# A change to a kernel

A Trainium2 kernel in Tile. Each change is traced through the code before it is run; then its result is given, and at the end why.

## The inputs

The reference program's inputs, by name, type and shape:

~~~text
x: float32 [8, 512, 256]
ctx_1024: float32 [8, 512, 256]
mask_1x1xSxS2_ik0: int32 [1, 1, 512, 512]
g_xattn: float32 [1]
g_ffn: float32 [1]
L0_xattn_wq: float32 [256, 256]
L0_xattn_bq: float32 [256]
L0_xattn_wk: float32 [256, 256]
L0_xattn_bk: float32 [256]
L0_xattn_wv: float32 [256, 256]
L0_xattn_bv: float32 [256]
L0_xattn_wo: float32 [256, 256]
L0_xattn_bo: float32 [256]
L0_ffn_router_w: float32 [256, 8]
L0_ffn_router_b: float32 [8]
L0_ffn_expert_up: float32 [8, 1024, 256]
L0_ffn_expert_down: float32 [8, 256, 1024]
~~~

## The kernel

This version passes the check below. Parts that the changes do not touch are left out, as marked.

~~~python
from collections import deque
from contextlib import ExitStack
import concourse.bass as bass
import concourse.tile as tile
from concourse import mybir
from concourse.ap import dram_disjoint_views
from concourse.masks import make_identity
from concourse._compat import with_exitstack
F32 = mybir.dt.float32
I32 = mybir.dt.int32
U32 = mybir.dt.uint32
BF16 = mybir.dt.bfloat16
AF = mybir.ActivationFunctionType
ALU = mybir.AluOpType
AX = mybir.AxisListType
PSUM = bass.MemoryType.PSUM
P = 128
B, S, D = 8, 512, 256
H, DH = 16, 16
E, FF = 8, 1024
DC = D // P
QT = S // P
FC = FF // P
EPS = 1e-5
NEG = -1e9
WINDOW = P
RSQRT_MAGIC = 1597463007.0
TOKENS = B * S
GROUP = 2 * P
PAIRS = 2 * TOKENS // GROUP
SINGLES = E
TABLE = TOKENS // GROUP
PARTS = (3, 6, B, B)
ENDS = [-(-(b * S * 2 - E * (GROUP - 1)) // GROUP) for b in PARTS[:2]] + [PAIRS]
SIZES = [ENDS[0], ENDS[1] - ENDS[0], ENDS[2] - ENDS[1], SINGLES]
OFTEN = SINGLES // 2
TABLES = E * TABLE + SIZES[2]
ENTRY = 16
FIELDS = 3
JOBS = [(k, n) for k in range(2) for n in range(SIZES[k])]
# ... lines 41 to 44 left out
MAIN = len(JOBS)
JOBS += [(3, n) for n in range(OFTEN, SINGLES)]
@with_exitstack
def flamingo_layer(ctx: ExitStack, tc: tile.TileContext, a: dict, out: bass.AP):
    nc = tc.nc
    const = ctx.enter_context(tc.tile_pool(name="const", bufs=1))
    keep = ctx.enter_context(tc.tile_pool(name="keep", bufs=1))
    def fixed(shape, name, dtype=F32):
        return const.tile(shape, dtype, tag=name, name=name)
    xs = {}
# ... lines 55 to 58 left out
    def token_rows(ap, b):
        return ap[b * S : (b + 1) * S, :].rearrange("(t p) d -> p t d", p=P)
    def load_x(b, pool=keep, queue=nc.sync):
        xs[b] = pool.tile([P, QT, D], F32, tag="x", name=f"x{b}", bufs=5 if b else 1)
        queue.dma_start(out=xs[b], in_=token_rows(a["x"], b))
    w = {}
    for n in ("wqT", "woT"):
        w[n] = fixed([P, DC, D], n)
    early = ExitStack()
    mk = early.enter_context(tc.tile_pool(name="mask", bufs=1))
    def load_mask(pool):
        t = pool.tile([P, QT, S], I32, tag="mask_i", name="mask_i")
        for i in range(QT):
            nc.sync.dma_start(out=t[:, i, :], in_=a["mask"][i * P : (i + 1) * P, :])
        return t
    mask_i = load_mask(mk)
    load_x(0, queue=nc.scalar)
# ... lines 76 to 83 left out
    tg = fixed([P, 2], "tg")
    def load_w(n):
        nc.sync.dma_start(out=w[n], in_=a[n].rearrange("(c p) d -> p c d", p=P))
    keys_i = mk.tile([P, S], I32, tag="keys_i", name="keys_i")
# ... lines 88 to 95 left out
    ones = fixed([P, P], "ones")
# ... lines 97 to 102 left out
    before = fixed([P, P], "before")
# ... lines 104 to 112 left out
    def clear_table(t):
        many = t.rearrange("p (n c) -> p n c", c=ENTRY)[:, : TABLES * GROUP // P // 11]
        nc.gpsimd.memset(many, 0)
        nc.gpsimd.memset(many[:, :, 0], TOKENS)
        nc.gpsimd.memset(many[:, :, 1], TOKENS - 1)
        n = many.shape[1]
        nc.sync.dma_start(
            out=table.rearrange("(p r n) c -> p r (n c)", p=P, n=n),
            in_=t[:, : n * ENTRY].unsqueeze(1).to_broadcast([P, TABLES * GROUP // P // n, n * ENTRY]),
        )
# ... lines 123 to 128 left out
    full_i = mk.tile([P, 2 * TABLE], I32, tag="full_i", name="full_i")
# ... lines 130 to 132 left out
    slot_i = mk.tile([P, max(SIZES)], I32, tag="slot_i", name="slot_i")
    nc.gpsimd.iota(slot_i, pattern=[[1, max(SIZES)]], base=0, channel_multiplier=0)
    slot = fixed([P, max(SIZES)], "slot")
    nc.gpsimd.tensor_copy(slot, slot_i)
    ones_b = mk.tile([P, P], BF16, tag="ones_b", name="ones_b")
# ... lines 138 to 141 left out
    filled = keep.tile([P, E], F32, tag="filled", name="filled")
    nc.vector.tensor_scalar(filled, iota, float(TOKENS), None, ALU.mult)
    half = fixed([P, 2], "half")
    ident_v = ident.rearrange("p (g r i) -> p g r i", r=2, i=DH)
    for r in range(2):
        tc.keep_in_program_order(nc.vector.tensor_reduce(half[:, r : r + 1], ident_v[:, :, r, :], AX.XY, ALU.add))
    tops = [fixed([P, QT, 2 * (P + DH)], f"tops{c}") for c in range(DC)]
    for t in tops:
        nc.gpsimd.memset(t, 0.0)
    def measure(small, jobs, pin=False):
        nm = "_".join(f"{which}{b}" for b, which in jobs)
        n = len(jobs) * QT
        said = {}
        def column(name, i=0):
            return small.tile([P, 2 * QT], F32, tag=name, name=f"{name}_{nm}_{i}", bufs=3)[:, :n]
        def look(k):
            if "mv" not in said:
                said["mv"] = small.tile([P, 2 * QT, 2], F32, tag="mv", name=f"mv_{nm}", bufs=2)
            for t in range(QT):
                st = small.tile([P, 6], F32, tag="st", name=f"st_{nm}_{k}_{t}", bufs=4)
                ins = nc.vector.bn_stats(st, xs[jobs[k][0]][:, t, :])
                if t == 0 and pin:
                    tc.keep_in_program_order(ins)
                nc.vector.bn_aggr(said["mv"][:, k * QT + t, :], st)
        def settle(pin=False):
            mv = said["mv"]
            v = column("var")
            ins = nc.vector.tensor_scalar(v, mv[:, :n, 1], EPS, None, ALU.add)
            if pin:
                tc.keep_in_program_order(ins)
            y = column("rstd")
            nc.vector.tensor_scalar(y.bitcast(I32), v.bitcast(I32), -0.5, RSQRT_MAGIC, ALU.mult, ALU.add)
            for i in range(3):
                yy = column("yy", i)
                nc.vector.tensor_tensor(yy, y, y, ALU.mult)
                hv = column("hv", i)
                nc.vector.scalar_tensor_tensor(hv, yy, -0.5, v, ALU.mult, ALU.mult)
                y2 = column("rstd", i + 1) if i < 2 else column("rstd_end")
                nc.vector.scalar_tensor_tensor(y2, hv, 1.5, y, ALU.add, ALU.mult)
                y = y2
            shift = column("shift")
            nc.vector.scalar_tensor_tensor(shift, mv[:, :n, 0], -1.0, y, ALU.mult, ALU.mult)
            said["rstd"], said["shift"] = y, shift
        return said, [lambda k=k: look(k) for k in range(len(jobs))], settle
    def shared(p2, small, bank):
        def layernorms(jobs, pin=False, measured=None):
            said, looks, settle = measured or measure(small, [job[:2] for job in jobs], pin)
            def own(k):
                b, which, dst = jobs[k]
                def scale(ts):
                    if ts[0] == 0:
                        said[k] = p2.tile([P, QT, D], F32, tag="xn", name=f"xn_{which}_{b}")
                    for t in ts:
                        at = k * QT + t
                        ins = nc.scalar.activation(
                            said[k][:, t, :], xs[b][:, t, :], AF.Identity,
                            bias=said["shift"][:, at : at + 1], scale=said["rstd"][:, at : at + 1],
                        )
                        if t == ts[0] and pin:
                            tc.keep_in_program_order(ins)
                def turn(c):
                    ps = bank(f"xnT_ps_{which}_{b}_{c}")
                    for t in range(QT):
                        nc.tensor.transpose(ps[:, t * P : (t + 1) * P], said[k][:, t, c * P : (c + 1) * P], ident)
                    nc.scalar.copy((dst() if callable(dst) else dst)[:, c, :], ps)
                return (
                    lambda: said[k], [lambda ts=ts: scale(ts) for ts in ((0, 1), (2, 3))],
                    [lambda c=c: turn(c) for c in range(DC)],
                )
            return looks, settle, [own(k) for k in range(len(jobs))]
        def over_e(ap):
            return ap.unsqueeze(2).to_broadcast([P, QT, E])
        def over_t(ap):
            return ap.unsqueeze(1).to_broadcast([P, QT, E])
        def finish(b):
            x2T = p2.tile([P, DC, S], F32, tag="xnT", name=f"x2T{b}", bufs=1)
            said = {}
            def t3(name, dtype=F32):
                return small.tile([P, QT, E], dtype, tag=name, name=f"{name}{b}", bufs=2)
            def t2(name):
                return small.tile([P, QT], F32, tag=name, name=f"{name}{b}", bufs=2)
            def keep_rows(xn):
                nc.sync.dma_start(out=token_rows(rows, b), in_=xn)
            def keep_x():
                nc.sync.dma_start(out=token_rows(out, b), in_=xs[b])
            def logits():
                ps = bank(f"route_ps{b}")[:, :P]
                for dc in range(DC):
                    for t in range(QT):
                        nc.tensor.matmul(
                            ps[32 * t : 32 * t + 32, :], lhsT=rw[:, dc, :], rhs=x2T[:, dc, t * P : (t + 1) * P],
                            start=(dc == 0), stop=(dc == DC - 1),
                        )
                said["lgT"] = small.tile([P, P], F32, tag="lgT", name=f"lgT{b}", bufs=1)
                nc.scalar.copy(said["lgT"], ps)
            def route():
                ps = bank(f"lg_ps{b}")[:, :P]
                nc.tensor.transpose(ps, said["lgT"], ident)
# ... lines 240 to 260 left out
                picks = small.tile([P, QT, 2, E], F32, tag="picks", name=f"picks{b}", bufs=2)
# ... lines 262 to 268 left out
            def place():
# ... lines 270 to 274 left out
                counts = small.tile([P, 2, QT, E], F32, tag="counts", name=f"counts{b}", bufs=2)
# ... lines 276 to 281 left out
                at = small.tile([P, QT, 2], F32, tag="at", name=f"at{b}", bufs=2)
# ... lines 283 to 299 left out
            def enter(t):
                for i in range(2):
                    nc.gpsimd.indirect_dma_start(
                        out=table_parts[2 * t + i][:, :],
                        out_offset=bass.IndirectOffsetOnAxis(ap=place_i[:, t, i : i + 1], axis=0),
                        in_=entries[:, b % 2, t % QT, i, :], in_offset=None,
                    )
            places = [place] + [lambda t=t: enter(t) for t in range(b * QT, (b + 1) * QT)]
            return x2T, keep_x, keep_rows, logits, route, places
        return layernorms, finish
    load_w("wqT")
    wkv = fixed([P, DC, 2 * D], "wkv")
    for i, n in enumerate(("wkT", "wvT")):
        nc.sync.dma_start(out=wkv[:, :, i * D : (i + 1) * D], in_=a[n].rearrange("(c p) d -> p c d", p=P))
        w[n] = wkv[:, :, i * D : (i + 1) * D]
    load_w("woT")
    own = fixed([P, 1], "own")
    tc.keep_in_program_order(nc.vector.tensor_copy(own, own_i))
    keys = mk.tile([P, S], F32, tag="keys", name="keys")
    tc.keep_in_program_order(nc.vector.tensor_copy(keys, keys_i))
    ahead = mk.tile([P, 2, S], F32, tag="ahead", name="ahead")
    tc.keep_in_program_order(nc.vector.tensor_scalar(ahead[:, 0, :], keys, -1.0, float(S), ALU.mult, ALU.add))
# ... lines 322 to 329 left out
    act = mk.tile([P, S], F32, tag="act", name="act")
    first = fixed([P, 1], "first")
    window = fixed([P, 1], "window")
    window_i = fixed([P, 1], "window_i", I32)
    near_i = fixed([P, 1], "near_i", I32)
    with early, tc.tile_pool(name="ps_mask", bufs=1, space=PSUM) as ps_mask:
        def column(name, n=1):
            return mk.tile([P, n], F32, tag=name, name=name)
        def bank_0(name):
            return ps_mask.tile([P, 512], F32, tag="g", name=name, bufs=5)
        dropped = mk.tile([P, QT, S], BF16, tag="dropped", name="dropped")
        def compare(t):
            ins = nc.vector.tensor_scalar(dropped[:, t, :], mask_i[:, t, :], 0.0, None, ALU.is_equal)
            tc.keep_in_program_order(ins)
        norms_0 = measure(const, [(0, "a")], True)
        compare(0)
        compare(1)
        norms_0[1][0]()
        compare(2)
        compare(3)
        n_ps = ps_mask.tile([P, S], F32, tag="n", name="n_ps")
        for t in range(QT):
            nc.tensor.matmul(n_ps, lhsT=ones_b, rhs=dropped[:, t, :], start=(t == 0), stop=(t == QT - 1))
        nc.vector.tensor_scalar(act, n_ps, float(S), None, ALU.is_lt)
        junk = column("junk", S)
        uneven, end = column("uneven"), column("end")
        def most(src, dst):
            return nc.vector.tensor_tensor_reduce(
                junk, src, act, scale=1.0, scalar=0.0, op0=ALU.mult, op1=ALU.max, accum_out=dst
            )
        most(ahead[:, 0, :], first)
# ... lines 361 to 363 left out
        at = nc.values_load(
            window_i[0:1, 0:1], engines=(mybir.EngineType.SP,), min_val=0, max_val=S - WINDOW,
            skip_runtime_bounds_check_because="it is the lesser of the first key and S - WINDOW",
        )
        def load_window(pool, b):
            t = pool.tile([P, DC, WINDOW], F32, tag="win", name=f"win{b}", bufs=3 if b else 1)
            nc.sync.dma_start(
                out=t, in_=a["ctxT"][b].rearrange("(c p) s -> p c s", p=P)[:, :, bass.ds(at, WINDOW)]
            )
            return t
        win = load_window(mk, 0)
        for dst, src in (
            (gates[:, 0:1], a["g_xattn"].partition_broadcast(P)),
# ... lines 377 to 382 left out
        ):
            tc.keep_in_program_order(nc.sync.dma_start(out=dst, in_=src))
        norms_0[2](True)
        kept = fixed([P, 1], "kept")
        here = fixed([P, 1], "here")
        tc.keep_in_program_order(nc.vector.tensor_scalar(here, own, window, None, ALU.add))
        eq = column("eq", S)
        nc.vector.tensor_scalar(eq, keys, here, None, ALU.is_equal)
        nc.vector.tensor_tensor_reduce(eq, eq, act, scale=1.0, scalar=0.0, op0=ALU.mult, op1=ALU.max, accum_out=kept)
        diag = column("diag", P)
        nc.vector.tensor_scalar(diag, ident, kept, None, ALU.mult)
        row_ps = ps_mask.tile([P, P], F32, tag="row", name="row_ps")
        nc.tensor.matmul(row_ps, lhsT=ones, rhs=diag, start=True, stop=True)
        lead = fixed([P, 1], "lead")
        nc.vector.tensor_tensor(lead, here, first, ALU.is_equal)
        drop = column("drop", P)
        nc.vector.tensor_scalar(drop, row_ps, -1.0, 1.0, ALU.mult, ALU.add)
        pick = fixed([P, P], "pick")
        nc.vector.scalar_tensor_tensor(pick, drop, lead, diag, ALU.mult, ALU.add)
        bks = fixed([P, 2, DC], "bks")
        for i in range(2):
            ins = nc.vector.tensor_scalar(bks[:, i, :], bk, half[:, 1 - i : 2 - i], None, ALU.mult)
            tc.keep_in_program_order(ins)
        bqs = fixed([P, DC], "bqs")
        tc.keep_in_program_order(nc.vector.tensor_scalar(bqs, bq, 1.0 / DH**0.5, None, ALU.mult))
        def keep_ones(t):
            tc.keep_in_program_order(nc.vector.tensor_scalar(t[:, :, DH:], t[:, :, DH:], kept, None, ALU.mult))
        keep_ones(vals[0])
        tc.keep_in_program_order(most(ahead[:, 1, :], end))
        most(n_ps, uneven)
        near = column("near")
        nc.vector.tensor_tensor(near, end, first, ALU.subtract)
        nc.vector.tensor_scalar(near, near, float(WINDOW), None, ALU.is_le)
        nc.vector.scalar_tensor_tensor(near, end, 1.0, near, ALU.is_ge, ALU.mult)
        nc.vector.scalar_tensor_tensor(near, uneven, 0.0, near, ALU.is_le, ALU.mult)
        tc.keep_in_program_order(nc.vector.tensor_copy(near_i, near))
        for t in vals[1:]:
            keep_ones(t)
        def project(b, pool, bank, xnT, win):
            q, k, km, v = made_of(b)
            said = {}
            def keys_values():
                ps = bank(f"kv_ps{b}")
                for dc in range(DC):
                    nc.tensor.matmul(
                        ps, lhsT=win[:, dc, :], rhs=wkv[:, dc, :], start=(dc == 0), stop=(dc == DC - 1)
                    )
                said["kn"] = pool.tile([P, D], F32, tag="kn", name=f"kn{b}", bufs=1)
                nc.scalar.copy(said["kn"], ps[:, :D])
                nc.scalar.activation(
                    v[:, :, :DH], ps[:, D:].rearrange("p (h d) -> p h d", d=DH), AF.Identity, scale=kept
                )
            def keys_T():
                ps = bank(f"k_ps{b}")
                for c in range(DC):
                    nc.tensor.matmul(
                        ps[:, c * WINDOW : (c + 1) * WINDOW], lhsT=said["kn"][:, c * P : (c + 1) * P], rhs=pick,
                        start=True, stop=True,
                    )
                for i in range(2):
                    for c in range(DC):
                        nc.scalar.activation(
                            k[:, c, i, :], ps[:, c * WINDOW : (c + 1) * WINDOW], AF.Identity,
                            bias=bks[:, i, c : c + 1], scale=half[:, 1 - i : 2 - i],
                        )
            def keys_less():
                for i in range(2):
                    ins = nc.scalar.activation(km[:, :, i, :], k[:, :, i, :], AF.Identity, bias=less[:, i : i + 1])
                    tc.keep_in_program_order(ins)
            def queries(c):
                ps = bank(f"q_ps{b}_{c}")
                for dc in range(DC):
                    nc.tensor.matmul(
                        ps, lhsT=w["wqT"][:, dc, c * P : (c + 1) * P], rhs=xnT[:, dc, :],
                        start=(dc == 0), stop=(dc == DC - 1),
                    )
                nc.scalar.activation(q[:, c, :], ps, AF.Identity, bias=bqs[:, c : c + 1], scale=1.0 / DH**0.5)
            return keys_values, keys_T, keys_less, [lambda c=c: queries(c) for c in range(DC)]
        def made_of(b):
            return qs[b % 2], ks[b % 2], kms[b % 2], vals[b % 3]
        xnT_0 = mk.tile([P, DC, S], F32, tag="xnT", name="n_xnT0")
        _, scales, turns = shared(mk, const, bank_0)[0]([(0, "a", xnT_0)], True, norms_0)[2][0]
        keys_values, keys_T, keys_less, queries = project(0, mk, bank_0, xnT_0, win)
        for step in (*scales, keys_values, *turns, keys_T, *queries, keys_less):
            step()
        tc.keep_in_program_order(nc.scalar.activation(tg, gates, AF.Tanh))
    def experts(pool, seen, half_bank, bank, row_bank):
        plans = pool("plan", 1)
# ... lines 471 to 474 left out
        def halves(s):
            return 1 if JOBS[s][0] == 3 else 2
        def plan(k):
# ... lines 478 to 481 left out
            def planned(shape, name, dtype=F32):
                return plans.tile(shape, dtype, tag=f"{name}{k}", name=f"{name}{k}")
            def scratch(shape, name):
                return plans.tile(shape, F32, tag=name, name=f"{name}{k}")
# ... lines 486 to 537 left out
        def planned_for(s):
            k, n = JOBS[s]
            return (*tables[k], n)
        def number(row, n, most):
            return nc.values_load(
                row[0:1, n : n + 1], engines=(mybir.EngineType.SP,), min_val=0, max_val=most,
                skip_runtime_bounds_check_because="it counts the experts or the lines that begin before a group",
            )
        def list_rows(s):
            _, line_i, listed, n = planned_for(s)
            w = halves(s)
            lines = E * 2 * TABLE // w + SIZES[JOBS[s][0]]
            line = number(line_i, n, lines - 1)
            nc.sync.dma_start(
                out=listed[:, n],
                in_=table[: lines * w * P].rearrange("(r h p) c -> p r h c", h=w, p=P)[
                    :, bass.ds(line, 1), :, :FIELDS
                ].rearrange("p o h c -> p (o h) c"),
            )
        def load(s):
            whose_i, _, _, n = planned_for(s)
            e = number(whose_i, n, E - 1)
            up = weights.tile([P, DC, FF], F32, tag="up", name=f"up{s}")
            down = weights.tile([P, FC, D], F32, tag="down", name=f"down{s}")
            nc.sync.dma_start(out=up, in_=a["upT"][bass.ds(e, 1)].rearrange("o (c p) f -> p (o c) f", p=P))
            nc.sync.dma_start(out=down, in_=a["downT"][bass.ds(e, 1)].rearrange("o (c p) d -> p (o c) d", p=P))
            loaded[s] = (up, down)
        def rows_of(src, s, h, dst):
            _, _, listed, n = planned_for(s)
            nc.gpsimd.indirect_dma_start(
                out=dst, out_offset=None, in_=src[: seen[JOBS[s][0]], :],
                in_offset=bass.IndirectOffsetOnAxis(ap=listed[:, n, h, 1:2], axis=0),
            )
        def fetch(s):
            xg = gather.tile([P, 2, D], F32, tag="xg", name=f"xg{s}")
            for h in range(halves(s)):
                rows_of(rows, s, h, xg[:, h, :])
            fetched[s] = xg
        def turn(s):
            xg, w = fetched.pop(s), halves(s)
            ps = row_bank(f"x_ps{s}").rearrange("p (c r) -> p c r", c=DC)
            for dc in range(DC):
                for h in range(w):
                    nc.tensor.transpose(ps[:, dc, h * P : (h + 1) * P], xg[:, h, dc * P : (dc + 1) * P], ident)
            xT = gather.tile([P, DC, GROUP], F32, tag="xT", name=f"xT{s}", bufs=2)
            nc.vector.tensor_copy(xT[:, :, : w * P], ps[:, :, : w * P])
            turned[s] = xT
        def go_up(s, f):
            up, xT, n = loaded[s][0], turned[s], halves(s) * P
            if f == 0:
                made[s] = hpool.tile([P, FC, GROUP], F32, tag="hT", name=f"hT{s}")
            ps = half_bank(f"h_ps{s}_{f}").rearrange("p (i r) -> p i r", i=2)
            for i in range(2):
                for dc in range(DC):
                    nc.tensor.matmul(
                        ps[:, i, :n], lhsT=up[:, dc, (f + i) * P : (f + i + 1) * P], rhs=xT[:, dc, :n],
                        start=(dc == 0), stop=(dc == DC - 1),
                    )
            nc.scalar.activation(made[s][:, f : f + 2, :n], ps[:, :, :n], AF.Gelu)
        def fetch_y(s):
            ys[s] = gather.tile([P, 2, D], F32, tag="y", name=f"y{s}", bufs=2)
            for h in range(halves(s)):
                rows_of(out, s, h, ys[s][:, h, :])
# ... lines 601 to 616 left out
        def ups(s):
            return [lambda f=f: go_up(s, f) for f in range(0, FC, 2)]
        def downs(s):
            return [lambda h=h: go_down(s, h) for h in range(halves(s))]
        def compute(s, end, first):
            steps = [lambda: fetch(s + 2)] if s + 2 < end else []
            if s > first:
# ... lines 624 to 652 left out
    def attend_near(att):
        pool = lambda name, bufs, **kw: att.enter_context(tc.tile_pool(name=name, bufs=bufs, **kw))
# ... lines 655 to 657 left out
        def bank(name):
            return ps_g.tile([P, 512], F32, tag="g", name=name)
        plans, list_rows, fetch, load, turn_rows, ups, fetch_y, downs, compute, compute_extra = experts(
            pool, [b * S for b in PARTS], lambda name: ps_s.tile([P, 512], F32, tag="s", name=name), bank,
            lambda name: ps_o.tile([P, 512], F32, tag="av", name=name),
        )
        p2 = pool("near2", 2)
        small = pool("near_small", 4)
        layernorms, finish = shared(p2, small, bank)
        wins = {}
        def load_win(b):
            wins[b] = load_window(p2, b)
        load_win(1)
        load_x(1, p2)
        def scale_out():
            bias_ps = bank("bias_ps")[:, :D]
            for c in range(DC):
                rows_c = p2.tile([P, P], F32, tag="bv_rows", name=f"bv_rows{c}", bufs=1)
                nc.vector.tensor_scalar(rows_c, ones, bvT[:, c : c + 1], None, ALU.mult)
                nc.tensor.matmul(bias_ps, lhsT=rows_c, rhs=w["woT"][:, c, :], start=(c == 0), stop=(c == DC - 1))
            nc.vector.tensor_tensor(bo, bias_ps, bo, ALU.add)
            nc.vector.tensor_scalar(bo, bo, tg[:, 0:1], None, ALU.mult)
            nc.vector.tensor_scalar(w["woT"], w["woT"], tg[:, 0:1], None, ALU.mult)
        def add_bias(b):
            nc.gpsimd.tensor_tensor(xs[b], xs[b], bo.unsqueeze(1).to_broadcast([P, QT, D]), ALU.add)
        def prepare(b):
            xnT[b] = p2.tile([P, DC, S], F32, tag="xnT", name=f"n_xnT{b}", bufs=1)
            keys_values, keys_T, keys_less, queries = project(b, p2, bank, xnT[b], wins[b])
            return keys_values, keys_T, keys_less, lambda: add_bias(b), queries
        def find_tops(b, c, tp):
            q, k = made_of(b)[:2]
            top = tops[c]
            ps = [ps_s.tile([P, 2, 2, WINDOW], F32, tag="s", name=f"t_ps{b}_{c}_{tp}_{j}") for j in range(4)]
# ... lines 691 to 704 left out
        def lower_tops(b, c, i):
            q = made_of(b)[0]
            if i == 0:
                lowered[b, c] = p2.tile([P, 2, S], F32, tag="ql", name=f"ql{b}_{c}")
            ps = bank(f"top_ps{b}_{c}_{i}")
            for t in range(QT):
                nc.tensor.transpose(ps[:, t * P : (t + 1) * P], tops[c][:, t, P * i : P * i + P], ident)
            nc.vector.scalar_tensor_tensor(
                lowered[b, c][:, i, :], q[:, c, :], half[:, 1 - i : 2 - i], ps, ALU.mult, ALU.add
            )
        def weights_T(b, c, i):
            km = made_of(b)[2]
            pT = p2.tile([P, 4, S], F32, tag="pT", name=f"n_pT{b}_{c}_{i}")
            ps = [ps_s.tile([P, S], F32, tag="s", name=f"w_ps{b}_{c}_{i}_{j}") for j in range(4)]
# ... lines 719 to 728 left out
        def weigh(b, c, i, pT):
            if i == 0:
                outs[b, c] = p2.tile([P, S // 32, 2, DH], F32, tag="o", name=f"n_o{b}_{c}", bufs=1)
            o, r = outs[b, c], 1 - i
            av = ps_o.tile([P, S], F32, tag="av", name=f"n_av{b}_{c}_{i}")
# ... lines 734 to 739 left out
            raw = p2.tile([P, S // 32, 2, DH], F32, tag="raw", name=f"raw{b}_{c}_{i}", bufs=1)
            nc.vector.transpose(raw.rearrange("p k i d -> p (k i d)"), av)
            inv = small.tile([P, S // 32], F32, tag="inv", name=f"inv{b}_{c}_{i}", bufs=2)
# ... lines 743 to 746 left out
            if i == 1:
                oT = p2.tile([P, S], F32, tag="oT", name=f"oT{b}_{c}")
                nc.vector.transpose(oT, o.rearrange("p k i d -> p (k i d)"))
                outs[b, c] = oT
        def project_out(b, ts):
            ps = bank(f"proj_ps_{b}_{ts[0]}").rearrange("p (t d) -> p t d", d=D)
            for t in ts:
                for c in range(DC):
                    nc.tensor.matmul(
                        ps[:, t - ts[0], :], lhsT=outs[b, c][:, t * P : (t + 1) * P], rhs=w["woT"][:, c, :],
                        start=(c == 0), stop=(c == DC - 1),
                    )
            mine = xs[b][:, ts[0] : ts[0] + len(ts), :]
            nc.vector.tensor_tensor(mine, ps, mine, ALU.add)
        normal = {}
        def normalize(*jobs):
            looks, settle, each = layernorms(jobs, True)
            for job, own in zip(jobs, each):
                normal[job[:2]] = own
            return looks, settle
        def between(old, new, next_):
            plan = {(g, n): [] for g in range(4) for n in range(3)}
            def put(g, n, *steps):
                plan[g, n] += steps
            jobs = []
# ... lines 772 to 779 left out
            if new is not None:
                keys_values, keys_T, keys_less, bias, queries = prepare(new)
                _, scales, turns = normal[new, "a"]
                put(0, 2 if new == 1 else 0, keys_values)
                put(0, 1, *scales)
                put(1, 1, *turns, keys_T)
                put(3, 0, keys_less)
                put(2, 0, queries[0])
                put(2, 1, queries[1])
                if new == 2:
                    put(0, 2, scale_out)
                    put(1, 0, lambda: add_bias(0))
                    put(1, 2, lambda: add_bias(1))
                if new > 1:
                    put(2, 0, bias)
            if next_ is not None:
                put(0, 2, looks[-1])
            if old is not None:
                rows_f, scales, turns = normal[old, "f"]
                put(0, 1, lambda: project_out(old, (0, 1)))
                put(1, 0, lambda: project_out(old, (2, 3)), keep_x)
                put(1, 1, looks[0])
            if jobs:
                put(1, 2, settle)
            if old is not None:
                put(2, 0, *scales)
                put(2, 2, lambda: keep_rows(rows_f()))
                put(3, 0, *turns)
                put(3, 1, logits)
                put(3, 2, route)
# ... lines 810 to 813 left out
        def begin():
            for s in range(2):
                list_rows(s)
            for s in range(2):
                fetch(s)
                load(s)
            for s in range(2, SIZES[0]):
                list_rows(s)
# ... lines 822 to 837 left out
        DONE = 4
        xnT, later = {}, deque()
        looks, settle = normalize((1, "a", lambda: xnT[1]))
        for step in (*looks, settle):
            step()
        behind = None
        for b in range(-1, B):
            if b + 3 < B:
                load_x(b + 3, p2)
            if b + 3 < B:
                load_win(b + 3)
            if b == -1:
                clear_table(p2.tile([P, S], I32, tag="raw", name="none", bufs=1))
# ... lines 851 to 887 left out
        (place, enter, _), (last, enter_last, counts) = later
        mixed = [step for pair in zip(rest, [place, *enter] + [wait] * len(rest)) for step in pair]
        spread = [step for one in enter_last for step in (one, wait, wait)]
        queue = deque([*mixed, wait, last, *spread, *counts])
        for s in range(DONE, MAIN):
# ... lines 893 to 897 left out
    def attend_anywhere(att):
        pool = lambda name, bufs, **kw: att.enter_context(tc.tile_pool(name=name, bufs=bufs, **kw))
        p2 = pool("att2", 2)
        p4 = pool("att4", 3)
        small = pool("small", 4)
# ... lines 903 to 906 left out
        def bank(name):
            return ps_g.tile([P, 512], F32, tag="g", name=name)
        layernorms, finish = shared(p2, small, bank)
        ctxs = {}
        def divide(b, c, r, av, o):
            said = {}
            def fetch():
                said["raw"] = p2.tile([P, S], F32, tag="raw", name=f"raw_{b}_{c}_{r}")
                nc.scalar.copy(said["raw"], av)
            def turn():
                ps = bank(f"o_ps_{b}_{c}_{r}")
                for t in range(QT):
                    nc.tensor.transpose(ps[:, t * P : (t + 1) * P], said["raw"][:, t * P : (t + 1) * P], ident)
                parts = ps.rearrange("p (t j i) -> p t j i", t=QT, i=2 * DH)
                rinv = small.tile([P, QT, 4], F32, tag="rinv", name=f"rinv_{b}_{c}_{r}")
                nc.vector.reciprocal(rinv, parts[:, :, :, DH])
                nc.vector.tensor_tensor(
                    o[c].rearrange("p t (j r) d -> p t j r d", r=2)[:, :, :, r, :], parts[:, :, :, :DH], rinv.unsqueeze(3).to_broadcast([P, QT, 4, DH]), ALU.mult,
                )
            return [fetch, turn]
        def project_out(b, t, o):
            said = {}
            def turn():
                ps = bank(f"oT_ps_{b}_{t}")
                for c in range(DC):
                    nc.tensor.transpose(ps[:, c * P : (c + 1) * P], o[c][:, t].rearrange("p h d -> p (h d)"), ident)
                oT = p2.tile([P, DC, P], F32, tag="oT", name=f"oT_{b}_{t}")
                nc.scalar.copy(oT.rearrange("p c q -> p (c q)"), ps[:, :D])
                said["oT"] = oT
            def add():
                ps = bank(f"proj_ps_{b}_{t}")
                for c in range(DC):
                    nc.tensor.matmul(
                        ps[:, :D], lhsT=said["oT"][:, c, :], rhs=w["woT"][:, c, :],
                        start=(c == 0), stop=(c == DC - 1),
                    )
                y = p2.tile([P, D], F32, tag="y", name=f"y_{b}_{t}")
                nc.vector.tensor_tensor(y, ps[:, :D], bo, ALU.add)
                nc.vector.scalar_tensor_tensor(
                    xs[b][:, t, :], y, tg[:, 0:1], xs[b][:, t, :], ALU.mult, ALU.add
                )
            return [turn, add]
        def load_ctx(b):
            t = p2.tile([P, DC, S], F32, tag="ctxT", name=f"ctxT{b}")
            nc.sync.dma_start(out=t, in_=a["ctxT"][b].rearrange("(c p) s -> p c s", p=P))
            ctxs[b] = t
        vals = [vpool.tile([P, QT, H, 2 * DH], F32, tag=f"v{i}", name=f"v{i}") for i in range(2)]
# ... lines 954 to 956 left out
        clear_table(p2.tile([P, S], I32, tag="raw", name="none"))
        mask_i = load_mask(p2)
        negm = vpool.tile([P, QT, S], F32, tag="negm", name="negm")
        qscale = vpool.tile([P, 2, S], F32, tag="qscale", name="qscale")
        nc.vector.tensor_scalar(negm, mask_i, 0.0, NEG, ALU.is_equal, ALU.mult)
        some = vpool.tile([P, QT], F32, tag="some", name="some")
# ... lines 963 to 965 left out
        for t in range(QT):
            diag = small.tile([P, P], F32, tag="diag", name=f"diag{t}")
# ... lines 968 to 972 left out
        def prepare(b):
            xnT = p2.tile([P, DC, S], F32, tag="xnT", name=f"xnT{b}", bufs=1)
            kT = p2.tile([P, DC, S], F32, tag="kT", name=f"kT{b}")
            q = p2.tile([P, 2, DC, S], F32, tag="q", name=f"q{b}")
            v = vals[b % 2]
            qkv[b] = (q, kT, v)
            ctxT = ctxs[b]
            def project(wt, src, c, name):
                ps = bank(f"{name}_ps_{b}_{c}")
                for dc in range(DC):
                    nc.tensor.matmul(
                        ps, lhsT=w[wt][:, dc, c * P : (c + 1) * P], rhs=src[:, dc, :],
                        start=(dc == 0), stop=(dc == DC - 1),
                    )
                return ps
            def keys(c):
                ps = project("wkT", ctxT, c, "k")
                nc.scalar.activation(kT[:, c, :], ps, AF.Identity, bias=bk[:, c : c + 1])
            def queries(c):
                ps = project("wqT", xnT, c, "q")
                for r in range(2):
                    nc.vector.scalar_tensor_tensor(
                        q[:, r, c, :], ps, bq[:, c : c + 1], qscale[:, r, :], ALU.add, ALU.mult
                    )
            def values(t):
                ps = bank(f"v_ps_{b}_{t}")
                for dc in range(DC):
                    nc.tensor.matmul(
                        ps[:, :D], lhsT=ctxT[:, dc, t * P : (t + 1) * P], rhs=w["wvT"][:, dc, :],
                        start=(dc == 0), stop=(dc == DC - 1),
                    )
                nc.vector.tensor_tensor(
                    v[:, t, :, :DH], ps[:, :D].rearrange("p (h d) -> p h d", d=DH),
                    bv.rearrange("p (h d) -> p h d", d=DH), ALU.add,
                )
            (look,), settle, ((_, scales, turns),) = layernorms([(b, "a", xnT)])
            return (
                [lambda c=c: keys(c) for c in range(DC)]
                + [look, settle, *scales, *turns]
                + [lambda c=c: queries(c) for c in range(DC)]
                + [lambda t=t: values(t) for t in range(QT)]
            )
        def end(b):
            x2T, keep_x, keep_rows, logits, route, place = finish(b)
            (look,), settle, ((normal, scales, turns),) = layernorms([(b, "f", x2T)])
            return [keep_x, look, settle, *scales, lambda: keep_rows(normal()), *turns, logits, route, *place]
        def scores(b, h, t):
# ... lines 1020 to 1022 left out
            ps = ps_s.tile([P, S], F32, tag="s", name=f"s_{b}_{h}_{t}")
# ... lines 1024 to 1027 left out
            pe = p4.tile([P, S], F32, tag="pe", name=f"pe_{b}_{h}_{t}", bufs=5)
            nmax = small.tile([P, 1], F32, tag="nmax", name=f"nmax_{b}_{h}_{t}", bufs=6)
# ... lines 1030 to 1034 left out
        def turn_weights(b, h, t, pe, pT, on_vector):
            ps = bank(f"pT_ps_{b}_{h}_{t}")
            for k in range(QT):
                nc.tensor.transpose(ps[:, k * P : (k + 1) * P], pe[:, k * P : (k + 1) * P], ident)
            src = ps.rearrange("p (k q) -> p k q", q=P)
            dst = pT[:, :, t * P : (t + 1) * P]
            if on_vector:
                nc.vector.tensor_copy(dst, src)
            else:
                nc.scalar.copy(dst, src)
        def weigh(b, h, k, pT, av):
            lo = 32 * ((h % 8) // 2)
            nc.tensor.matmul(
                av[lo : lo + 32, :], lhsT=qkv[b][2][:, k, h, :], rhs=pT[:, k, :], start=(k == 0), stop=(k == QT - 1)
            )
        BEHIND = 2
        GROUPS = [(c, r) for c in range(2) for r in range(2)]
# ... lines 1052 to 1054 left out
        def second_stage(n):
            b, h, t, pe = scored.popleft()
            if t == 0:
                open_tiles["pT"] = p2.tile([P, QT, S], F32, tag="pT", name=f"pT_{b}_{h}")
            pT = open_tiles["pT"]
            turn_weights(b, h, t, pe, pT, n % 3 == 0)
            if t == QT - 1:
                weighing.extend((b, h, k, pT) for k in range(QT))
        def third_stage():
            b, h, k, pT = weighing.popleft()
            if k == 0 and h % 8 < 2:
                open_tiles["av"] = ps_av.tile([P, S], F32, tag="av", name=f"av_{b}_{h}")
            av = open_tiles["av"]
            weigh(b, h, k, pT, av)
            if k == QT - 1 and h % 8 >= 6:
                if (h // 8, h % 2) == GROUPS[0]:
                    open_tiles["o"] = [
                        p2.tile([P, QT, H // 2, DH], F32, tag=f"o{c}", name=f"o{b}_{c}", bufs=1) for c in range(2)
# ... lines 1073 to 1081 left out
        for step in prepare(0):
            step()
        n = 0
        for b in range(B):
            if b + 1 < B:
                load_x(b + 1, p2)
# ... lines 1088 to 1117 left out
    with which.Else():
        with ExitStack() as att:
            attend_anywhere(att)
        with ExitStack() as exp:
            pool = lambda name, bufs, **kw: exp.enter_context(tc.tile_pool(name=name, bufs=bufs, **kw))
            ps_h, ps_g = pool("ps_h", 4, space=PSUM), pool("ps_e", 4, space=PSUM)
            plans, list_rows, fetch, load, turn_rows, _, _, _, compute, compute_extra = experts(
                pool, [TOKENS] * len(PARTS),
                lambda name: ps_h.tile([P, 512], F32, tag="h", name=name),
                *[lambda name: ps_g.tile([P, 512], F32, tag="e", name=name)] * 2,
# ... lines 1128 to 1140 left out
def kernel(**inputs):
# ... lines 1142 to 1144 left out
    def flat(name, *shape):
        return np.ascontiguousarray(inputs[name]).reshape(*shape)
    def turned(name, *axes):
        return np.ascontiguousarray(np.asarray(inputs[name]).transpose(*axes))
# ... lines 1149 to 1169 left out
    for name, v in given.items():
        arrays[f"in_{name}"] = v
        args[name] = nc.dram_tensor(f"in_{name}", v.shape, mybir.dt.from_np(v.dtype), kind="ExternalInput").ap()
    out = nc.dram_tensor("out_0", (B * S, D), F32, kind="ExternalOutput").ap()
# ... lines 1174 to 1178 left out
~~~

## The check

Each version is built for the chip and then run in the instruction-level simulator with its race detector on. The run must end, and the outputs must be finite and agree with the reference within bounds. A version can fail by a data race, a semaphore race, a deadlock, NaN or inf, wrong values, a read of memory that it has not written, or a refusal by the build. The simulator fills memory that was never written with NaN and refuses most reads of bytes that still belong to an earlier tile. Tile gives a tile its slot at its first write; tiles of one tag take their slots in the order in which the code first writes them, while other ready work may be reordered; a deadlock over slots is found when the kernel is built.

## Change 1, to the kernel above

~~~diff
--- before.py
+++ after.py
@@ -1,5 +1,6 @@
 from collections import deque
 from contextlib import ExitStack
+from itertools import islice
 import concourse.bass as bass
 import concourse.tile as tile
 from concourse import mybir
@@ -59,7 +60,7 @@
     def token_rows(ap, b):
         return ap[b * S : (b + 1) * S, :].rearrange("(t p) d -> p t d", p=P)
     def load_x(b, pool=keep, queue=nc.sync):
-        xs[b] = pool.tile([P, QT, D], F32, tag="x", name=f"x{b}", bufs=5 if b else 1)
+        xs[b] = xs[b - 6] if b >= 6 else pool.tile([P, QT, D], F32, tag="x", name=f"x{b}", bufs=4 if b > 1 else 2)
         queue.dma_start(out=xs[b], in_=token_rows(a["x"], b))
     w = {}
     for n in ("wqT", "woT"):
@@ -147,7 +148,9 @@
         tc.keep_in_program_order(nc.vector.tensor_reduce(half[:, r : r + 1], ident_v[:, :, r, :], AX.XY, ALU.add))
     tops = [fixed([P, QT, 2 * (P + DH)], f"tops{c}") for c in range(DC)]
     for t in tops:
-        nc.gpsimd.memset(t, 0.0)
+        nc.scalar.activation(
+            t.rearrange("p t x -> p (t x)"), ones[:, :1].to_broadcast([P, QT * 2 * (P + DH)]), AF.Identity, scale=0.0
+        )
     def measure(small, jobs, pin=False):
         nm = "_".join(f"{which}{b}" for b, which in jobs)
         n = len(jobs) * QT
@@ -163,29 +166,35 @@
                 if t == 0 and pin:
                     tc.keep_in_program_order(ins)
                 nc.vector.bn_aggr(said["mv"][:, k * QT + t, :], st)
-        def settle(pin=False):
+        def settle_ops():
             mv = said["mv"]
             v = column("var")
-            ins = nc.vector.tensor_scalar(v, mv[:, :n, 1], EPS, None, ALU.add)
-            if pin:
-                tc.keep_in_program_order(ins)
+            yield lambda: nc.vector.tensor_scalar(v, mv[:, :n, 1], EPS, None, ALU.add)
             y = column("rstd")
-            nc.vector.tensor_scalar(y.bitcast(I32), v.bitcast(I32), -0.5, RSQRT_MAGIC, ALU.mult, ALU.add)
+            yield lambda: nc.vector.tensor_scalar(y.bitcast(I32), v.bitcast(I32), -0.5, RSQRT_MAGIC, ALU.mult, ALU.add)
             for i in range(3):
                 yy = column("yy", i)
-                nc.vector.tensor_tensor(yy, y, y, ALU.mult)
+                yield lambda y=y, yy=yy: nc.vector.tensor_tensor(yy, y, y, ALU.mult)
                 hv = column("hv", i)
-                nc.vector.scalar_tensor_tensor(hv, yy, -0.5, v, ALU.mult, ALU.mult)
+                yield lambda yy=yy, hv=hv: nc.vector.scalar_tensor_tensor(hv, yy, -0.5, v, ALU.mult, ALU.mult)
                 y2 = column("rstd", i + 1) if i < 2 else column("rstd_end")
-                nc.vector.scalar_tensor_tensor(y2, hv, 1.5, y, ALU.add, ALU.mult)
+                yield lambda y=y, y2=y2, hv=hv: nc.vector.scalar_tensor_tensor(y2, hv, 1.5, y, ALU.add, ALU.mult)
                 y = y2
             shift = column("shift")
-            nc.vector.scalar_tensor_tensor(shift, mv[:, :n, 0], -1.0, y, ALU.mult, ALU.mult)
             said["rstd"], said["shift"] = y, shift
+            yield lambda: nc.vector.scalar_tensor_tensor(shift, mv[:, :n, 0], -1.0, y, ALU.mult, ALU.mult)
+        def settle(pin=False, many=None):
+            if "ops" not in said:
+                said["ops"] = settle_ops()
+            for op in islice(said["ops"], many):
+                ins = op()
+                if pin:
+                    tc.keep_in_program_order(ins)
         return said, [lambda k=k: look(k) for k in range(len(jobs))], settle
     def shared(p2, small, bank):
         def layernorms(jobs, pin=False, measured=None):
-            said, looks, settle = measured or measure(small, [job[:2] for job in jobs], pin)
+            said, looks, settle_all = measured or measure(small, [job[:2] for job in jobs], pin)
+            settle = lambda pin=False: settle_all(pin)
             def own(k):
                 b, which, dst = jobs[k]
                 def scale(ts):
@@ -312,7 +321,6 @@
     for i, n in enumerate(("wkT", "wvT")):
         nc.sync.dma_start(out=wkv[:, :, i * D : (i + 1) * D], in_=a[n].rearrange("(c p) d -> p c d", p=P))
         w[n] = wkv[:, :, i * D : (i + 1) * D]
-    load_w("woT")
     own = fixed([P, 1], "own")
     tc.keep_in_program_order(nc.vector.tensor_copy(own, own_i))
     keys = mk.tile([P, S], F32, tag="keys", name="keys")
@@ -342,15 +350,16 @@
             ins = nc.vector.tensor_scalar(dropped[:, t, :], mask_i[:, t, :], 0.0, None, ALU.is_equal)
             tc.keep_in_program_order(ins)
         norms_0 = measure(const, [(0, "a")], True)
-        compare(0)
-        compare(1)
+        settle_0 = norms_0[2]
         norms_0[1][0]()
-        compare(2)
-        compare(3)
+        for t in range(QT):
+            compare(t)
+            settle_0(True, 2)
+        settle_0(True, 2)
         n_ps = ps_mask.tile([P, S], F32, tag="n", name="n_ps")
         for t in range(QT):
             nc.tensor.matmul(n_ps, lhsT=ones_b, rhs=dropped[:, t, :], start=(t == 0), stop=(t == QT - 1))
-        nc.vector.tensor_scalar(act, n_ps, float(S), None, ALU.is_lt)
+        tc.keep_in_program_order(nc.vector.tensor_scalar(act, n_ps, float(S), None, ALU.is_lt))
         junk = column("junk", S)
         uneven, end = column("uneven"), column("end")
         def most(src, dst):
@@ -366,12 +375,15 @@
             skip_runtime_bounds_check_because="it is the lesser of the first key and S - WINDOW",
         )
         def load_window(pool, b):
-            t = pool.tile([P, DC, WINDOW], F32, tag="win", name=f"win{b}", bufs=3 if b else 1)
+            t = pool.tile([P, DC, WINDOW], F32, tag="win", name=f"win{b}", bufs=3 if b > 1 else 1)
             nc.sync.dma_start(
                 out=t, in_=a["ctxT"][b].rearrange("(c p) s -> p c s", p=P)[:, :, bass.ds(at, WINDOW)]
             )
             return t
         win = load_window(mk, 0)
+        settle_0(True)
+        load_x(1)
+        wins = {1: load_window(const, 1)}
         for dst, src in (
             (gates[:, 0:1], a["g_xattn"].partition_broadcast(P)),
             (gates[:, 1:2], a["g_ffn"].partition_broadcast(P)),
@@ -382,7 +394,7 @@
             (bv, a["bv"].partition_broadcast(P)),
         ):
             tc.keep_in_program_order(nc.sync.dma_start(out=dst, in_=src))
-        norms_0[2](True)
+        load_w("woT")
         kept = fixed([P, 1], "kept")
         here = fixed([P, 1], "here")
         tc.keep_in_program_order(nc.vector.tensor_scalar(here, own, window, None, ALU.add))
@@ -395,8 +407,16 @@
         nc.tensor.matmul(row_ps, lhsT=ones, rhs=diag, start=True, stop=True)
         lead = fixed([P, 1], "lead")
         nc.vector.tensor_tensor(lead, here, first, ALU.is_equal)
+        tc.keep_in_program_order(most(ahead[:, 1, :], end))
+        tc.keep_in_program_order(most(n_ps, uneven))
+        near = column("near")
+        nc.vector.tensor_tensor(near, end, first, ALU.subtract)
+        nc.vector.tensor_scalar(near, near, float(WINDOW), None, ALU.is_le)
+        nc.vector.scalar_tensor_tensor(near, end, 1.0, near, ALU.is_ge, ALU.mult)
+        nc.vector.scalar_tensor_tensor(near, uneven, 0.0, near, ALU.is_le, ALU.mult)
+        tc.keep_in_program_order(nc.vector.tensor_copy(near_i, near))
         drop = column("drop", P)
-        nc.vector.tensor_scalar(drop, row_ps, -1.0, 1.0, ALU.mult, ALU.add)
+        tc.keep_in_program_order(nc.vector.tensor_scalar(drop, row_ps, -1.0, 1.0, ALU.mult, ALU.add))
         pick = fixed([P, P], "pick")
         nc.vector.scalar_tensor_tensor(pick, drop, lead, diag, ALU.mult, ALU.add)
         bks = fixed([P, 2, DC], "bks")
@@ -408,14 +428,6 @@
         def keep_ones(t):
             tc.keep_in_program_order(nc.vector.tensor_scalar(t[:, :, DH:], t[:, :, DH:], kept, None, ALU.mult))
         keep_ones(vals[0])
-        tc.keep_in_program_order(most(ahead[:, 1, :], end))
-        most(n_ps, uneven)
-        near = column("near")
-        nc.vector.tensor_tensor(near, end, first, ALU.subtract)
-        nc.vector.tensor_scalar(near, near, float(WINDOW), None, ALU.is_le)
-        nc.vector.scalar_tensor_tensor(near, end, 1.0, near, ALU.is_ge, ALU.mult)
-        nc.vector.scalar_tensor_tensor(near, uneven, 0.0, near, ALU.is_le, ALU.mult)
-        tc.keep_in_program_order(nc.vector.tensor_copy(near_i, near))
         for t in vals[1:]:
             keep_ones(t)
         def project(b, pool, bank, xnT, win):
@@ -439,8 +451,8 @@
                         ps[:, c * WINDOW : (c + 1) * WINDOW], lhsT=said["kn"][:, c * P : (c + 1) * P], rhs=pick,
                         start=True, stop=True,
                     )
-                for i in range(2):
-                    for c in range(DC):
+                for c in range(DC):
+                    for i in range(2):
                         nc.scalar.activation(
                             k[:, c, i, :], ps[:, c * WINDOW : (c + 1) * WINDOW], AF.Identity,
                             bias=bks[:, i, c : c + 1], scale=half[:, 1 - i : 2 - i],
@@ -463,7 +475,7 @@
         xnT_0 = mk.tile([P, DC, S], F32, tag="xnT", name="n_xnT0")
         _, scales, turns = shared(mk, const, bank_0)[0]([(0, "a", xnT_0)], True, norms_0)[2][0]
         keys_values, keys_T, keys_less, queries = project(0, mk, bank_0, xnT_0, win)
-        for step in (*scales, keys_values, *turns, keys_T, *queries, keys_less):
+        for step in (*scales, *turns, queries[0], keys_values, keys_T, queries[1], keys_less):
             step()
         tc.keep_in_program_order(nc.scalar.activation(tg, gates, AF.Tanh))
     def experts(pool, seen, half_bank, bank, row_bank):
@@ -664,15 +676,12 @@
         p2 = pool("near2", 2)
         small = pool("near_small", 4)
         layernorms, finish = shared(p2, small, bank)
-        wins = {}
         def load_win(b):
             wins[b] = load_window(p2, b)
-        load_win(1)
-        load_x(1, p2)
         def scale_out():
             bias_ps = bank("bias_ps")[:, :D]
             for c in range(DC):
-                rows_c = p2.tile([P, P], F32, tag="bv_rows", name=f"bv_rows{c}", bufs=1)
+                rows_c = small.tile([P, P], F32, tag="lgT", name=f"bv_rows{c}", bufs=1)
                 nc.vector.tensor_scalar(rows_c, ones, bvT[:, c : c + 1], None, ALU.mult)
                 nc.tensor.matmul(bias_ps, lhsT=rows_c, rhs=w["woT"][:, c, :], start=(c == 0), stop=(c == DC - 1))
             nc.vector.tensor_tensor(bo, bias_ps, bo, ALU.add)
@@ -782,10 +791,16 @@
                 _, scales, turns = normal[new, "a"]
                 put(0, 2 if new == 1 else 0, keys_values)
                 put(0, 1, *scales)
-                put(1, 1, *turns, keys_T)
-                put(3, 0, keys_less)
-                put(2, 0, queries[0])
-                put(2, 1, queries[1])
+                if new == 1:
+                    put(1, 1, *turns)
+                    put(2, 1, keys_T)
+                    put(3, 1, queries[0])
+                    put(3, 2, queries[1], keys_less)
+                else:
+                    put(1, 1, *turns, keys_T)
+                    put(3, 0, keys_less)
+                    put(2, 0, queries[0])
+                    put(2, 1, queries[1])
                 if new == 2:
                     put(0, 2, scale_out)
                     put(1, 0, lambda: add_bias(0))
@@ -793,14 +808,14 @@
                 if new > 1:
                     put(2, 0, bias)
             if next_ is not None:
-                put(0, 2, looks[-1])
+                put(*((2, 2) if old is None else (0, 2)), looks[-1])
             if old is not None:
                 rows_f, scales, turns = normal[old, "f"]
                 put(0, 1, lambda: project_out(old, (0, 1)))
                 put(1, 0, lambda: project_out(old, (2, 3)), keep_x)
                 put(1, 1, looks[0])
             if jobs:
-                put(1, 2, settle)
+                put(*((3, 1) if old is None else (1, 2)), settle)
             if old is not None:
                 put(2, 0, *scales)
                 put(2, 2, lambda: keep_rows(rows_f()))
@@ -844,7 +859,6 @@
         for b in range(-1, B):
             if b + 3 < B:
                 load_x(b + 3, p2)
-            if b + 3 < B:
                 load_win(b + 3)
             if b == -1:
                 clear_table(p2.tile([P, S], I32, tag="raw", name="none", bufs=1))
@@ -1084,7 +1098,8 @@
         n = 0
         for b in range(B):
             if b + 1 < B:
-                load_x(b + 1, p2)
+                if b:
+                    load_x(b + 1, p2)
                 load_ctx(b + 1)
             if b == 0:
                 steps.extend(prepare(1))
~~~

### Trace

1. Hunks in order.
   - `islice` is imported.
   - `load_x`: x0 and x1 share tag "x" of `keep` (2 slots). x2 to x5 take 4 slots of `p2`. x6 and x7 are the x0 and x1 tiles themselves.
   - `tops` are zeroed by ScalarE instead of GpSimd.
   - `settle` becomes a generator consumed in portions, and each portion may be pinned.
   - `layernorms` wraps `settle_all`.
   - The `woT` load moves later.
   - `look` now precedes the compares, and settle operations are interleaved with them. `act` is pinned.
   - `win1` goes to `const`. x1 and `win1` are loaded before the branch.
   - The `end`/`uneven`/`near` block moves before `drop`.
   - In `keys_T` the loops over i and c are swapped. The step order for batch 0 changes.
   - `bv_rows` takes tag "lgT" of `small`.
   - In `between`, the places for `new == 1` and for `old is None` change.
   - The fallback branch no longer loads x1.

2. Generator. `islice(said["ops"], 2)` takes two items and stops without drawing a third. The items are: 1 var, 2 magic, 3 to 5 the first Newton round, 6 to 8 the second, 9 to 11 the third, 12 shift.
   - The loop over t = 0..3 consumes 8, the next `settle_0(True, 2)` takes 9 and 10, and the later `settle_0(True)` takes 11 and 12.
   - Does a late-bound y spoil an operand? `yield lambda y=y, yy=yy` and its siblings bind at creation. The shift lambda reads y after its last assignment, and it is called before the generator resumes.
   - `v` never changes, and `mv = said["mv"]` runs at the first draw, after `look`.
   - `said["rstd"], said["shift"] = y, shift` runs just before item 12, which precedes every `scale`. Each operand is therefore right.
   - Tag "rstd" has three tiles on 3 slots, as do "yy" and "hv", so batch 0 reuses no slot.

3. The wrapper. `settle = lambda pin=False: settle_all(pin)` is called as `settle()` elsewhere. `many=None` makes `islice` run to the end, so all 12 run at once, unpinned. The batch-0 call takes only element [2] of the `layernorms` result and does not settle again.

4. Zeroing `tops`. The input is `ones[:, :1].to_broadcast([P, QT * 2 * (P + DH)])`, which is 4 * 288 = 1152 elements with step 0; the output is the same 1152 flat.
   - The Trainium skill gives ACTIVATE as func(scale * in + bias), so 0 * 1 + 0 = 0, provided `ones` is finite.
   - The fill of `ones` lies in left-out lines ahead of this place. `row_ps` and `rows_c` depend on its holding ones everywhere.
   - Both operands are SBUF fp32 and legal for ScalarE, and Tile orders the two engines. This closes.

5. x0 and x1. `xs[b] = xs[b - 6] if b >= 6`. In the near path the loop at b loads b + 3: b = -1 loads x2, b = 2 loads x5, b = 3 writes x6 over x0, b = 4 writes x7 over x1.
   - Does anything still need x0 by then? Its last uses are `project_out(0, ...)`, `keep_x`, the f look and the f scales, all steps of the `between` whose old is 0. The arguments to `between` are left out.
   - Formerly x6 took the slot of x1 at the same iteration with bufs = 5, so batch 1 had to be finished there. Batch 0 is earlier still.
   - x7 formerly took x2's slot at b = 4; now it takes x1's. The write follows reads in code order, so Tile supplies the wait.
   - x2 to x5 no longer reuse any slot.

6. Fallback branch. `xs[1]` must be the tile loaded before the branch. The near path is traced first and rebinds `xs[2]` to `xs[7]`, but `xs[0]` and `xs[1]` remain the `keep` tiles.
   - `if b: load_x(b + 1, p2)` loads x2 at b = 1, before batch 2 is prepared. x6 is loaded at b = 5 and x7 at b = 6, long after the ends of batches 0 and 1.
   - At run time only one branch executes, so x1 holds its input. Writes to x0 inside the first branch (`add_bias(0)`) already existed, so sharing such a tile across the branches is not a new shape of dependency.

7. Windows. `win1` in `const` has one slot, and the `wins` dictionary is filled in the enclosing function before `attend_near` reads it.
   - `load_win(b + 3)` starts at 2 and writes items only, so the closure is legal.
   - win5 at b = 2 takes the slot of win2. win2's only read is the `keys_values` of new = 2, which comes earlier. The register `at` is set before `load_window(const, 1)`.

8. The moved `near` block. `most(ahead[:, 1, :], end)` and `most(n_ps, uneven)` need `act`, `ahead` and `n_ps`, all written earlier. Only one input of the second is in PSUM, which the Trainium skill allows on VectorE.
   - `near` still reads `end`, `first` and `uneven` after their writers. `junk` is rewritten on the same engine under Tile's tracking.
   - Can the extra pins form a cycle? `act` waits for the `n_ps` matmuls, which wait for the four pinned compares. `drop` waits for `row_ps`, then `diag`, then `kept`, all earlier in code. No pinned instruction depends on a later one.

9. Batch 0 order. Bank tiles by first write: xnT c0, xnT c1, q0, kv, k, q1, six on 5 slots. q1 waits for the copy out of xnT c0, which precedes it. `queries[0]` reads `bqs`, written above. `keys_T` reads `kn` after `keys_values`. The swapped loops write disjoint parts of k.

10. `rows_c` under tag "lgT": [P, P] fp32, bufs = 1, the same as lgT. rows 0 is released by its matmul, then rows 1, and an lgT is released by `route`'s transpose. No tile of the tag waits for a later one.

11. `between`. For `new == 1`: `keys_values` (0,2), turns (1,1), `keys_T` (2,1), `queries[0]` (3,1), then `queries[1]` and `keys_less` (3,2).
    - Writers precede readers within the plan: kn before `keys_T`, `xnT` before the queries, k before `keys_less`.
    - For `old is None`, the look at (2,2) precedes settle at (3,1), and the scales that use it come in the next `between`.
    - Could batch 1's q be read inside the same pass, for instance by a `find_tops(1, ...)` at group 3? The loop that calls it is left out.
    - One printed hint: `scale_out` at (0,2) for new == 2 must precede any `project_out`, which stands at (0,1). So old is not 0 in that pass, and batches seem to be prepared two ahead of old. Batch 1's queries would then be needed only after pass -1 ends. The point stays a small residual risk.

12. Space. x1 adds 4096 B in `keep` and `win1` adds 1024 B in `const`. Near `p2` loses 4096 B for x and 512 B for `bv_rows`, so that path grows 512 B and the fallback attention 1024 B. The early phase and the fallback experts grow 5120 B. The totals cannot be formed from the printed lines.

13. `load_w("woT")` is still traced before both branches, hence before `scale_out` and both forms of `project_out`.

14. Weighing. No printed line gives a fault. The riskiest new access is the DMA of x6 into x0's tile, closed by `xs[b - 6]` being the same tracked tile at a greater distance than the earlier five-slot reuse. What remains is the late place of batch 1's queries and the unseen space total. The forecast is that the version passes.

Verdict before the run: it passes the check (chance of passing: 80 in 100).

### Result

The version passed the check.

## Why change 1 passed

A near version deadlocked:

~~~text
DeadlockException: Deadlock detected!
Tile groups1_3488 (needed by I-3489, InstMemset from kernel.py::510) is waiting for a slot of tag 'groups' of pool 'plan' (bufs=1); all of that tag's slots are held by groups0_2119.
Tile x6_1582 (needed by I-1583, InstDMACopy from kernel.py::65) is waiting for a slot of tag 'x' of pool 'near2' (bufs=4); all of that tag's slots are held by x2_389, x3_516, x4_824, x5_1180.
If the tiles on a line above must be live at the same time, raise bufs= for their tag or give some of them another tag.
  line 1190, in kernel: with tile.TileContext(nc) as tc:
~~~

From that version to this one:

~~~diff
--- before.py
+++ after.py
@@ -61,6 +61,5 @@
         return ap[b * S : (b + 1) * S, :].rearrange("(t p) d -> p t d", p=P)
     def load_x(b, pool=keep, queue=nc.sync):
-        bufs = 2 if pool is keep else 4
-        xs[b] = pool.tile([P, QT, D], F32, tag="x", name=f"x{b}", bufs=bufs)
+        xs[b] = xs[b - 6] if b >= 6 else pool.tile([P, QT, D], F32, tag="x", name=f"x{b}", bufs=4 if b > 1 else 2)
         queue.dma_start(out=xs[b], in_=token_rows(a["x"], b))
     w = {}
~~~

The likeliest place to break is the load of x6 at `b == 3`, from `load_x(b + 3, p2)` at the head of the iteration.

In the near version x2 to x5 fill the 4 slots of tag 'x' in 'near2'. x6 then needs a fifth slot, which means x2's. The message says exactly that: x6_1582, wanted by the InstDMACopy I-1583, waits while x2_389, x3_516, x4_824 and x5_1180 hold all four. x2 still has uses traced after that load, and among them the f scales of batch 2 need the `settle` that batch 2 shares with the look at x6, which needs the load, so its release cannot come first. The other printed line, groups1_3488 behind groups0_2119, is likely a consequence.

`xs[b] = xs[b - 6] if b >= 6` removes the request: x6 is the `keep` tile of x0 and x7 that of x1. No slot is asked for. The load is only a new write to a tracked tile, ordered after its earlier reads. The rule, from the message and the code, is that a tile needing a slot when all of its tag's slots are held waits for the release of an older one, whereas a rewrite waits only for accesses already traced.

The kernel before the change was protected by `bufs=5 if b else 1`: x1 to x5 held the five slots, so x6 took the one of x1, finished by then.

On a chip. No chip run of this version is shown, and a pass in the simulator leaves that open.

The trace in hindsight. Step 5 decided it: x6 lands on x0, earlier than the x1 slot it used to take, and x2 to x5 reuse nothing. The near run supports this, since x2 was still held when x6 was wanted.

Step 11 has one false remark, "batches seem to be prepared two ahead of old". Its own argument excludes old 0 at new 2, so the distance is more than two, three if both advance together. In step 5, "no longer reuse any slot" is wrong about the earlier kernel: with `bufs=5` x1 to x5 took five fresh slots, so x2 to x5 reused none there either.

The counts in steps 2, 9 and 12 hold: 12 items, six bank tiles on 5 slots, and growth of 512, 1024 and 5120 bytes.

Steps 4, 5, 7 and 11 rested partly on left-out lines. The pass settles, for the simulator, the space total and the late place of batch 1's queries.

To carry over. When tiles move out of a rotating tag and its `bufs` shrinks, find which older tile the next first write now displaces and whether that tile's last use is traced before it; a rewrite of a finished tile asks for no slot.
